# A change to a kernel

A Trainium2 kernel in raw Bass. Each change is traced through the code before it is run; then its result is given, and at the end why.

## The inputs

From the reference program:

~~~python
kernel_name = 'mk_prb_d1_jaxref_r8_18a394'
~~~

The reference program's inputs, by name, type and shape:

~~~text
L0_attn_x: float32 [8, 512, 128]
L0_attn_c_attn_w: float32 [384, 128]
L0_attn_c_attn_b: float32 [384]
L0_attn_q2l_w: float32 [32, 8]
L0_attn_q2l_b: float32 [32]
L0_attn_kv2l_w: float32 [32, 8]
L0_attn_kv2l_b: float32 [32]
L0_attn_l2o_w: float32 [8, 32]
L0_attn_l2o_b: float32 [8]
L0_attn_wqk_w: float32 [32, 32]
L0_attn_wqk_b: float32 [32]
L0_attn_cproj_w: float32 [128, 128]
L0_attn_cproj_b: float32 [128]
L0_ffn_router_w: float32 [7, 128]
L0_ffn_routing_bias: float32 [7]
L0_ffn_sw1: float32 [352, 128]
L0_ffn_sw2: float32 [128, 352]
L0_ffn_sw3: float32 [352, 128]
L0_ffn_ew1: float32 [7, 352, 128]
L0_ffn_ew2: float32 [7, 128, 352]
L0_ffn_ew3: float32 [7, 352, 128]
~~~

## The kernel

This version passes the check below. Parts that the changes do not touch are left out, as marked.

~~~python
import numpy as np
import concourse.bass as bass
from concourse import mybir
from contextlib import ExitStack
F32 = mybir.dt.float32
F32R = mybir.dt.float32r
BF16 = mybir.dt.bfloat16
I32 = mybir.dt.int32
U32 = mybir.dt.uint32
ALU = mybir.AluOpType
ACT = mybir.ActivationFunctionType
AX = mybir.AxisListType
B, T, C = 8, 512, 128
H = 16
HD = C // H
L = 32
I = 352
E = 7
P = 128
N = B * T
NT = N // P
HG = P // L
G_PER_PAIR = H // HG
PAIRS = B // 2
PT = 2 * T
QT = T // P
STEPS = PAIRS * H
GROUPS = STEPS // HG
SLOTS = 5
SBANKS = 3
KROWS = 3 * L
SROWS = KROWS + 2
VW = HD + 1
VB = H + 2
PW = [T - P * j for j in range(QT)]
PCOLS = T + P
IC = [P, P, I - 2 * P]
TC = 512
TT = TC // P
CHUNKS = N // TC
CW = C + 2
YRING = 4
ETILES = NT + E - 1
ETABLE = ETILES + 2
# ... lines 45 to 50 stand in the diff
def columns(**widths):
    at, out = 0, {}
    for name, w in widths.items():
        out[name] = slice(at, at + w)
        at += w
    return out, at
EARLY, EARLY_W = columns(ident=P, wvr=VB * HD)
# ... lines 58 to 60 left out
LATE, LATE_W = columns(cosr=T, sinr=T, mask=T, wqk=P, wqk_b=1, lat_b=4)
def packed(table, width, **parts):
    out = np.zeros((P, width), np.float32)
    for name, where in table.items():
        part = np.asarray(parts[name], np.float32)
# ... lines 66 to 71 left out
def shape_constants():
# ... lines 73 to 82 left out
    return {
# ... lines 84 to 93 left out
        "tileno": np.broadcast_to(np.arange(ETABLE, dtype=np.float32), (P, ETABLE)),
    }
def build(nc, d, out):
    ctx = ExitStack()
    with ctx:
        def keep(name, shape, dt):
# ... lines 100 to 114 stand in the diff
                return attn_stack.enter_context(nc.sbuf_tensor(name, shape, dt))
            late = sb("late", [P, LATE_W], F32)
# ... lines 117 to 126 stand in the diff
        def sb(name, shape, dt):
            return tmp.enter_context(nc.sbuf_tensor(name, shape, dt))
        x = sb("x", [P, XRING, TT, C], F32)
        xn = sb("xn", [P, NT, CW], F32)
# ... lines 131 to 165 left out
        before, cnt, nt_e, end_e, off_e = (sb(name, [P, E], F32) for name in ("before", "cnt", "nt_e", "end_e",
                                                                             "off_e"))
        tot = pr
        tk1, tk2, tq1, tq2 = (dkq[:, kind, 1, :].bitcast(F32) for kind in range(4))
        ident, wvr = early[:, EARLY["ident"]], early[:, EARLY["wvr"]]
# ... lines 171 to 219 left out
        XT, VBK, HB, QB, SY, FB = bank[0:2], bank[2:4], bank[0:4], bank[4:6], bank[6], bank[7]
        X3 = d["x"].rearrange("(t p) c -> p t c", p=P)
        with nc.Block() as block:
            @block.sync
            def _(sp):
                for s, i in enumerate(ORDER):
                    if s >= XRING:
                        sp.wait_ge(xn_ready, TT * (s - XRING + 1))
                        sp.wait_ge(stats_ready, s - XRING + 1)
                    sp.dma_start(x[:, i % XRING, :, :], X3[:, TT * i:TT * (i + 1), :]).then_inc(x_in[i], 16)
                    if s == XRING - 1:
                        sp.dma_start(shared[:], d["shared"]).then_inc(shared_in, 16)
                sp.dma_start(wl2_raw[:], d["wl2"]).then_inc(wl2_in, 16)
                sp.dma_start(late[:], d["late"]).then_inc(late_in, 16)
                def store_base(c):
                    sp.wait_ge(so_added, c + 1)
                    sp.dma_start(out[TC * c:TC * (c + 1), :].rearrange("(t p) c -> p t c", p=P),
                                 x[:, c % XRING, :, :]).then_inc(base_out[c % XRING], 16)
                def reload(c):
                    sp.wait_ge(base_out[c % XRING], 16)
                    sp.dma_start(x[:, c % XRING, :, :], X3[:, TT * c:TT * (c + 1), :]).then_inc(x_again[c % XRING], 16)
                for c in range(CHUNKS):
                    cols = slice(TC * c, TC * (c + 1))
                    sp.wait_ge(qk_high, 2 * c + 2)
                    sp.wait_ge(qk_low, 2 * c + 2)
                    if c == 2:
                        sp.wait_ge(latent_out, 64)
                    for hl, tile in enumerate((qkH, qkL)):
                        sp.dma_start(latent[hl, :, :, cols].rearrange("k c n -> c k n"), tile[:].bitcast(F32)
                                     ).then_inc(latent_out, 16)
                    if c == 2:
                        for G in range(2):
                            for r, hl in enumerate((0, 0, 1)):
                                sp.dma_start(stk[L * r:L * (r + 1), G, :, :].bitcast(F32),
                                             latent[hl, :, L * G:L * (G + 1), 0:PT].rearrange("k i n -> i k n")
                                             ).then_inc(stk_set, 16)
                    if c:
                        store_base(c - 1)
                    if 2 <= c < 2 + XRING:
                        reload(c - 2 + XRING)
                store_base(CHUNKS - 1)
                sp.wait_ge(latent_out, 32 * CHUNKS)
                for i in range(XRING):
                    sp.wait_ge(base_out[i], 32)
                sp.wait_ge(late_in, 16)
                sp.wait_ge(stk_set, 96)
# ... lines 266 to 450 left out
                def split_product(out_, wH, wL, aH, aL):
                    nc.tensor.matmul(out_, wH, aH, start=True, stop=False)
                    nc.tensor.matmul(out_, wH, aL, start=False, stop=False)
                    return nc.tensor.matmul(out_, wL, aH, start=False, stop=True)
# ... lines 455 to 528 left out
            def _(dve):
# ... lines 530 to 702 left out
                def shared_add(c):
# ... lines 704 to 706 left out
                    for t in range(TT * c, TT * (c + 1)):
                        row = x[:, c % XRING, t % TT, :]
                        last = nc.vector.scalar_tensor_tensor(row, SY[:, C * (t % TT):C * (t % TT + 1)],
# ... lines 710 to 713 left out
                for c in range(CHUNKS):
# ... lines 715 to 724 left out
                    shared_gate(c, 2)
                    rope(c, 2)
                    route(c, 3)
# ... lines 728 to 739 stand in the diff
    yT = sb("yT", [C, QT * P], F32)
    xres = sb("xres", [P, 2 * QT, C], F32)
    scratch = sb("scratch", [P, 2, T], BF16)
# ... lines 743 to 748 stand in the diff
    S = bank[0:SBANKS]
    ST = bank[SBANKS:SBANKS + 2]
    Y, PA, M = bank[5], bank[6], bank[7]
    MXT = M[0:2 * QT, 0:P]
    y_clear, ones_set = sem("y_clear"), sem("ones_set")
    stk_in = [sem(f"stk_in{i}") for i in range(2)]
    pa_ready, pa_used = sem("pa_ready"), sem("pa_used")
    k_added, q_added, kh_ready, kl_ready = sem("k_added"), sem("q_added"), sem("kh_ready"), sem("kl_ready")
    wq_ready, qh_ready, qf_ready, ql_ready = sem("wq_ready"), sem("qh_ready"), sem("qf_ready"), sem("ql_ready")
    filled = [sem(f"filled{i}") for i in range(SLOTS)]
    mx_in = [sem(f"mx_in{i}") for i in range(2)]
    s_ready, s_max = sem("s_ready"), sem("s_max")
    mxT_ready, mxT_high, mxT_copied = sem("mxT_ready"), sem("mxT_high"), sem("mxT_copied")
    st_ready, exp_done, cut_done, pv_done = sem("st_ready"), sem("exp_done"), sem("cut_done"), sem("pv_done")
# ... lines 763 to 768 stand in the diff
    def live(G):
        return 1 <= G < GROUPS
    def latent_product(n):
        if n % 2 == 0 and (n + 8) % HG == 0 and live((n + 8) // HG):
            return (n + 8) // HG, 0
        if n % 2 == 0 and (n + 6) % HG == 0 and live((n + 6) // HG):
            return (n + 6) // HG, 1
        return None, None
    def turn_part(n):
        pair, part = (n - 20) // H, (n - 20) % H
# ... lines 779 to 787 left out
    with nc.Block() as block:
        @block.sync
        def _(sp):
            for n in range(FIRST, LAST):
                m = n + 1
                if 0 <= m < STEPS:
                    sp.wait_ge(mxT_copied, m + 1)
                    for hl in range(2):
                        sp.dma_start(KQ[KROWS + hl:KROWS + hl + 1, 1, m % SLOTS, :].bitcast(F32),
                                     mxT[:, m % 2, hl, :].bitcast(F32)).then_inc(mx_in[m % 2], 16)
                m = n + 4
                if 0 <= m < STEPS:
                    g, h, slot = m // HG, m % HG, m % SLOTS
                    if h == 0 and g:
                        sp.wait_ge(kl_ready, 2 * g)
                        sp.wait_ge(qh_ready, 2 * g)
                        sp.wait_ge(ql_ready, 2 * g)
                    if m >= SLOTS:
                        sp.wait_ge(st_ready, 8 * (m - SLOTS) + 8)
                    rows = slice(L * h, L * (h + 1))
# ... lines 808 to 816 stand in the diff
                sp.dma_start(out[rows, :].rearrange("(p t) c -> p t c", t=QT),
                             xres[:, QT * half:QT * (half + 1), :]).then_inc(mixed_out, 16)
        @block.gpsimd
        def _(pool):
            nc.gpsimd.memset(KQ[KROWS:P, 0, :, :].bitcast(F32), -1.0).then_inc(ones_set, 1)
            pool.wait_ge(ones_set, 1)
            def add_k(G, f):
                half = slice(T * f, T * (f + 1))
                pool.wait_ge(pa_used, 8 * (G - 1) + 2 * f + 2)
                nc.gpsimd.tensor_tensor(tk1[:, half], tk1[:, half], tk2[:, half], ALU.add).then_inc(k_added, 1)
            def add_q(G, f):
                half = slice(T * f, T * (f + 1))
                pool.wait_ge(pa_used, 8 * (G - 1) + 4 + 2 * f + 2)
                nc.gpsimd.tensor_tensor(tq1[:, half], tq1[:, half], tq2[:, half], ALU.add).then_inc(q_added, 1)
            def low_k(G, f):
                half = slice(T * f, T * (f + 1))
                pool.wait_ge(kh_ready, 2 * (G - 1) + f + 1)
                nc.gpsimd.tensor_tensor(dkq[:, KL, G % 2, half], tk1[:, half], dkq[:, KH, G % 2, half].bitcast(F32),
                                        ALU.subtract).then_inc(kl_ready, 1)
            def low_q(G, f):
                half = slice(T * f, T * (f + 1))
                pool.wait_ge(qf_ready, 2 * (G - 1) + f + 1)
                nc.gpsimd.tensor_tensor(dkq[:, QL, G % 2, half], tq2[:, half], dkq[:, QH, G % 2, half].bitcast(F32),
# ... lines 840 to 853 stand in the diff
                        step = min(PW[slot], PCOLS - PW[slot])
                        diag = prob[:, n % 4, slot, 0:2 * step].rearrange("p (b k) -> p b k", b=2)[:, :, 0:P]
# ... lines 856 to 862 stand in the diff
                half = slice(T * f, T * (f + 1))
                act.wait_ge(k_added, 2 * (G - 1) + f + 1)
                if G >= 2 and f == 0:
                    for m in range(HG * (G - 2), HG * (G - 1)):
                        act.wait_ge(filled[m % SLOTS], 48 * (m // SLOTS + 1))
                nc.scalar.copy(dkq[:, KH, G % 2, half], tk1[:, half]).then_inc(kh_ready, 1)
            def load_latents(G, r):
                pair, g = G // G_PER_PAIR, G % G_PER_PAIR
                if G >= 3 and r == 0:
                    act.wait_ge(pa_ready, 8 * (G - 2))
# ... lines 873 to 882 stand in the diff
                    act.dma_start(out[PT * pair:PT * (pair + 1), :].rearrange("(f p t) c -> p f (t c)", f=2, t=QT),
                                 xres[:].rearrange("p (f t) c -> p f (t c)", f=2)).then_inc(mixed_out, 16)
                if n % H == 9 and 0 <= n < STEPS:
                    pair = n // H
                    if pair:
                        act.wait_ge(mixed_out, 16 * pair)
# ... lines 889 to 891 left out
                for i in range(8):
# ... lines 893 to 903 left out
                    if i == 0 and 0 <= m < STEPS:
# ... lines 905 to 907 left out
                        nc.scalar.copy(mxT[:, m % 2, 0, :], MXT).then_inc(mxT_high, 1)
                    pair = values_of(n)
                    if i == 7 and n % 2 == 1 and pair is not None:
                        act.wait_ge(pv_done, pair + 1)
                        if pair:
                            act.wait_ge(z_ready, pair)
                        nc.scalar.copy(ysb[:], Y[:]).then_inc(y_copied, 1)
                    pair, f = turn_part(n)
                    if i == 3 and pair is not None:
# ... lines 917 to 923 stand in the diff
                        half = slice(T * wf, T * (wf + 1))
                        act.wait_ge(wq_ready, 2 * (wG - 1) + wf + 1)
                        nc.scalar.activation(dkq[:, QH, wG % 2, half], M[:], ACT.Identity, bias=wqk_b
                                             ).then_inc(qh_ready, 1)
# ... lines 928 to 939 stand in the diff
            def m_free():
                for key, s in (("mx", mxT_copied), ("z", z_used), ("yt", ynT_copied), ("o", o_added),
                               ("wq", qf_ready)):
                    if issued[key]:
                        pe.wait_ge(s, issued[key])
            def value_round(pair, j, first, final):
                batches, head = 2 * pair // H, 2 * pair % H
                if first:
                    if pair:
                        pe.wait_ge(y_copied, pair)
# ... lines 950 to 953 left out
                for b in range(2):
                    cell, at = prob_at(b, j)
                    for hp in range(2):
                        q = 2 * b + hp
                        last = nc.tensor.matmul(Y[L * q:L * q + VW, c0:T],
# ... lines 959 to 961 left out
                if final:
                    last.then_inc(pv_done, 1)
            def project(G, part, ab):
                f = part % 2
                kd = 2 - 2 * (part // 2) + ab
                use = 8 * (G - 1) + 2 * part + ab
                if part == 0 and ab == 0 and G >= 2:
                    pe.wait_ge(stk_in[G % 2], 48 * (G // 2))
                if use:
# ... lines 971 to 978 stand in the diff
                        for b in range(2):
                            q = QT - 1 - key_tile(b, slot)
                            w = max(P * (q + 1), 2 * P)
                            k = 8 * m + 2 * slot + b
                            if slot == 0 and b == 0:
                                pe.wait_ge(filled[m % SLOTS], 48 * (m // SLOTS + 1))
                            if k >= SBANKS:
                                pe.wait_ge(s_max, k - SBANKS + 1)
# ... lines 987 to 1014 left out
                    if slot == 1 and pair is not None:
                        m_free()
                        for t in range(QT):
                            last = nc.tensor.transpose(M[:, P * t:P * (t + 1)], yn[:, pair % 2, QT * f + t, :], ident)
# ... lines 1019 to 1028 left out
                    if slot == 1 and pair is not None:
                        pe.wait_ge(y_copied, pair + 1)
                        m_free()
                        Z = M[:].rearrange("p (b q c) -> p q b c", b=2, q=QT)
                        for q in range(QT):
                            last = nc.tensor.transpose(Z[:, q], ysb[:, P * q:P * (q + 1)], ident)
                        last.then_inc(z_ready, 1)
                        issued["z"] += 1
                    pair, f = out_part(n)
# ... lines 1038 to 1044 stand in the diff
                    pair = values_of(n)
                    if (n % 2, slot) == (0, 1) and pair is not None:
                        value_round(pair, 2, True, False)
                    if (n % 2, slot) == (0, 3) and pair is not None:
                        value_round(pair, 3, False, False)
                    if (n % 2, slot) == (1, 0) and pair is not None:
# ... lines 1051 to 1071 stand in the diff
            def rope(G, part, ab):
                f = part % 2
                half = slice(T * f, T * (f + 1))
                t1, t2 = ((tk1, tk2), (tq1, tq2))[part // 2]
                kd = 2 - 2 * (part // 2) + ab
                if G > 1 and part // 2 == 0 and ab == 0:
                    dve.wait_ge(kl_ready, 2 * (G - 2) + f + 1)
                if G > 1 and part // 2 == 1 and ab == 0:
                    dve.wait_ge(wq_ready, 2 * (G - 2) + f + 1)
                    dve.wait_ge(ql_ready, 2 * (G - 2) + f + 1)
# ... lines 1082 to 1090 stand in the diff
                        q = QT - 1 - key_tile(b, i // 2)
                        w = P * (q + 1)
                        k = 8 * m + i
                        dve.wait_ge(s_ready, k + 1)
                        if k >= 2:
                            dve.wait_ge(s_max, k - 1)
# ... lines 1097 to 1108 left out
                    if i == 7 and pair is not None:
                        dve.wait_ge(out_ready, 2 * pair + f + 1)
                        dve.wait_ge(xres_in, 16 * (pair + 1))
                        rows = xres[:, QT * f:QT * (f + 1), :].rearrange("p t c -> p (t c)")
# ... lines 1113 to 1116 left out
                    if i == 5 and pair is not None:
                        Z = M[:].rearrange("p (t h c) -> p t h c", t=2 * QT, h=2)
# ... lines 1119 to 1121 left out
                        batches, head = 2 * pair // H, 2 * pair % H
                        if head == 0 and batches >= 2:
                            dve.wait_ge(ynT_ready, 2 * (batches - 1))
                        o = yn[:, batches % 2, :, HD * head:HD * (head + 2)].rearrange("p t (h d) -> p t h d", h=2)
# ... lines 1126 to 1309 stand in the diff
    for h in range(n):
        out[h * a:(h + 1) * a, h * b:(h + 1) * b] = w
    return out
def kernel(L0_attn_x, L0_attn_c_attn_w, L0_attn_c_attn_b, L0_attn_q2l_w, L0_attn_q2l_b, L0_attn_kv2l_w,
# ... lines 1314 to 1332 left out
    w13 = np.concatenate([a(L0_ffn_ew1), a(L0_ffn_ew3)], axis=1).transpose(2, 0, 1)
    w2 = np.zeros((E, 3 * P, C), np.float32)
    w2[:, :I] = a(L0_ffn_ew2).transpose(0, 2, 1)
    k = shape_constants()
    arrays = {
# ... lines 1338 to 1350 left out
        "wl2": np.tile(kinds, (3, 1, 1)),
# ... lines 1352 to 1363 left out
~~~

## The check

Each version is built for the chip and then run in the instruction-level simulator with its race detector on. The run must end, and the outputs must be finite and agree with the reference within bounds. A version can fail by a data race, a semaphore race, a deadlock, NaN or inf, wrong values, a read of memory that it has not written, or a refusal by the build. The simulator fills memory that was never written with NaN and refuses most reads of bytes that still belong to an earlier tile.

## Change 1, to the kernel above

~~~diff
--- before.py
+++ after.py
@@ -45,6 +45,8 @@
 MASKED = -3.0e38
 SCALE = float(L) ** -0.5
 FIRST, LAST = -7, STEPS + 4
+XL, XV = 5, 3
+XW = ETABLE // XL
 KH, KL, QH, QL = range(4)
 XRING = 4
 ORDER = list(range(XRING, CHUNKS)) + list(range(XRING))
@@ -100,15 +102,18 @@
             return ctx.enter_context(nc.sbuf_tensor(name, shape, dt))
         def sem(name):
             return ctx.enter_context(nc.semaphore(name))
+        def under(*parts):
+            with ExitStack() as below:
+                return [below.enter_context(nc.sbuf_tensor(*part)) for part in parts]
         bank = [ctx.enter_context(nc.psum_tensor(f"bank{i}", [P, 512], F32)) for i in range(8)]
         latent = nc.dram_tensor("latent", [2, 2, C, N], F32, kind="Internal").ap()
         sorted_x = nc.dram_tensor("sorted_x", [ETABLE * P, CW], F32, kind="Internal").ap()
         early = keep("early", [P, EARLY_W], F32)
         tile_expert = keep("tile_expert", [P, ETABLE], I32)
         const_row = keep("const_row", [P, C], F32)
+        w13, = under(("w13", [C, E, 2 * I], F32))
+        w13L, = under(("w13L", [C, E, 2 * I], F32R))
         dkq = keep("dkq", [P, 4, 2, PT], F32R)
-        w13 = dkq[:].rearrange("p k g n -> p (k g n)")[:, 0:E * 2 * I].bitcast(F32).rearrange("p (e i) -> p e i", e=E)
-        w13_in, mixed_out = sem("w13_in"), sem("mixed_out")
         attn_stack = ExitStack()
         with attn_stack:
             def sb(name, shape, dt):
@@ -117,10 +122,12 @@
             wout = sb("wout", [C, C], F32)
             wl2 = sb("wl2", [KROWS, 4, P], F32R)
             v_all = sb("v_all", [P, NT, VB, VW], F32)
+            w13H, w2 = under(("w13H", [C, E, 2 * I], F32R), ("w2", [P, E, 3, C], F32))
             stk = sb("stk", [KROWS, 2, 2, PT], F32R)
+            turns = [sb(name, [P, PT], F32) for name in ("tk1", "tk2", "tq1", "tq2")]
             prologue(nc, d, bank, sem, early, tile_expert, const_row, wout, wl2, v_all, late, stk, dkq, latent, sorted_x, out)
-            attention(nc, d, bank, sem, sb, early, late, wout, wl2, v_all, stk, dkq, w13, w13_in, mixed_out, latent, out)
-        experts(nc, d, bank, sem, early, w13, w13_in, mixed_out, tile_expert, const_row, sorted_x, out)
+            attention(nc, d, bank, sem, sb, early, late, wout, wl2, v_all, stk, turns, dkq, (w13, w13H, w13L, w2),
+                      latent, tile_expert, const_row, sorted_x, out, under)
 def prologue(nc, d, bank, sem, early, tile_expert, const_row, wout, wl2, v_all, late, stk, dkq, latent, sorted_x, out):
     tmp = ExitStack()
     with tmp:
@@ -728,12 +735,13 @@
                     if c:
                         shared_add(c - 1)
                 shared_add(CHUNKS - 1)
-def attention(nc, d, bank, sem, sb, early, late, wout, wl2, v_all, stk, dkq, w13, w13_in, mixed_out, latent, out):
+def attention(nc, d, bank, sem, sb, early, late, wout, wl2, v_all, stk, turns, dkq, expert_weights, latent, tile_expert,
+              const_row, sorted_x, out, under):
+    _, g1 = under(("before_g1", [P, (SLOTS - 1) * PT], F32), ("g1", [P, 2, I], F32))
+    _, gg = under(("before_gg", [P, (2 * SLOTS - 1) * PT], F32), ("gg", [P, 2, I], F32))
     KQ = sb("KQ", [P, 2, SLOTS, PT], F32R)
-    tk1 = sb("tk1", [P, PT], F32)
-    tk2 = sb("tk2", [P, PT], F32)
-    tq1 = sb("tq1", [P, PT], F32)
-    tq2 = sb("tq2", [P, PT], F32)
+    tk1, tk2, tq1, tq2 = turns
+    w13, w13H, w13L, w2 = expert_weights
     prob = sb("prob", [P, 4, QT, PCOLS], F32)
     ysb = sb("ysb", [P, T], F32)
     yn = sb("yn", [P, 2, 2 * QT, C], F32)
@@ -743,6 +751,16 @@
     mx = sb("mx", [P, 2, 2 * QT], F32)
     mxT = sb("mxT", [2 * QT, 2, 2, P], F32R)
     rz = sb("rz", [P, 2 * QT, 2], F32)
+    xs_late = sb("xs_late", [P, (XL - XV) * XW, CW], F32)
+    xsH = sb("xsH", [C, 2, P], F32R)
+    xsL = sb("xsL", [C, 2, P], F32R)
+    token = sb("token", [P, ETILES], U32)
+    ye = sb("ye", [P, YRING, C], F32)
+    old_v = v_all[:].rearrange("p t b w -> p (t b w)")
+    xs_early = old_v[:, 0:XV * XW * CW].rearrange("p (t c) -> p t c", c=CW)
+    gT = old_v[:, XV * XW * CW:XV * XW * CW + 6 * P].rearrange("p (s k t) -> p s k t", s=2, k=3)
+    def xs(t):
+        return xs_early[:, t] if t < XV * XW else xs_late[:, t - XV * XW]
     ident = early[:, EARLY["ident"]]
     cosr, sinr, mask = late[:, LATE["cosr"]], late[:, LATE["sinr"]], late[:, LATE["mask"]]
     wqk, wqk_b, lat_b = late[:, LATE["wqk"]], late[:, LATE["wqk_b"]], late[:, LATE["lat_b"]]
@@ -763,6 +781,16 @@
     y_copied, z_ready, rz_ready, z_used = sem("y_copied"), sem("z_ready"), sem("rz_ready"), sem("z_used")
     ynT_ready, ynT_copied, out_ready, o_added = sem("ynT_ready"), sem("ynT_copied"), sem("out_ready"), sem("o_added")
     xres_in = sem("xres_in")
+    mixed_out, w13_in, w2_in = sem("mixed_out"), sem("w13_in"), sem("w2_in")
+    xs_in = [sem(f"xs_in{i}") for i in range(XL)]
+    w_high, w_low = sem("w_high"), sem("w_low")
+    xsT_ready, xs_high, xs_low = sem("xsT_ready"), sem("xs_high"), sem("xs_low")
+    h_ready, silu_done, gate_done = sem("h_ready"), sem("silu_done"), sem("gate_done")
+    gT_ready, gT_copied, ye_ready, ye_copied = sem("gT_ready"), sem("gT_copied"), sem("ye_ready"), sem("ye_copied")
+    tokens_ready = sem("tokens_ready")
+    scattered = [sem(f"scattered{i}") for i in range(2)]
+    XT, YE, GT = bank[4], bank[5], bank[6:8]
+    xs_rows = sorted_x.rearrange("(t p) c -> p t c", p=P)
     def chunk(n):
         k = n - FIRST
         return 1 + k // HG, k % HG
@@ -808,9 +836,6 @@
                     for r, parts in enumerate((slice(KH, QH + 1, 2), slice(KH, QL + 1, 3), slice(KL, QH + 1))):
                         sp.dma_start(KQ[L * r:L * (r + 1), :, slot, :].bitcast(F32),
                                      dkq[rows, parts, g % 2, :].bitcast(F32)).then_inc(filled[slot], 16)
-            for m in range(STEPS - HG, STEPS):
-                sp.wait_ge(filled[m % SLOTS], 48 * (m // SLOTS + 1))
-            sp.dma_start(w13, d["w13"]).then_inc(w13_in, 16)
             for half in range(2):
                 sp.wait_ge(o_added, 2 * (PAIRS - 1) + half + 1)
                 rows = slice(PT * (PAIRS - 1) + T * half, PT * (PAIRS - 1) + T * (half + 1))
@@ -840,14 +865,14 @@
                                         ALU.subtract).then_inc(ql_ready, 1)
             WORK = {(0, -1): (add_q, 1, 1), (0, 1): (low_k, 1, 1), (1, 1): (add_k, 0, 0), (1, 2): (low_q, 1, 0),
                     (2, -1): (low_q, 1, 1), (2, 0): (add_k, 0, 1), (3, -1): (add_q, 0, 0), (3, 2): (low_k, 0, 0)}
-            def work(n, slot):
+            def turn(n, slot):
                 G, part = chunk(n)
                 if (part, slot) in WORK:
                     op, back, f = WORK[part, slot]
                     if live(G - back):
                         op(G - back, f)
             for n in range(FIRST, LAST):
-                work(n, -1)
+                turn(n, -1)
                 for slot in range(QT):
                     if 0 <= n < STEPS:
                         pool.wait_ge(exp_done, 8 * n + 2 * slot + 2)
@@ -856,7 +881,17 @@
                         nc.gpsimd.affine_select(out=diag, in_=diag, compare_op=ALU.is_ge, fill=0.0, base=0,
                                                 pattern=[[0, 2], [1, P]], channel_multiplier=-1
                                                 ).then_inc(cut_done, 1)
-                    work(n, slot)
+                    turn(n, slot)
+            pool.wait_ge(mixed_out, 16 * (PAIRS + 1))
+            for t in range(ETILES):
+                pool.wait_ge(tokens_ready, t // XW + 1)
+                pool.wait_ge(ye_copied, t + 1)
+                if t >= 2:
+                    pool.wait_ge(scattered[t % 2], 16 * (t // 2))
+                pool.indirect_dma_start(out, bass.IndirectOffsetOnAxis(token[:, t:t + 1], 0), ye[:, t % YRING, :],
+                                        None, compute_op=ALU.add).then_inc(scattered[t % 2], 16)
+            for i in range(2):
+                pool.wait_ge(scattered[i], 16 * (ETILES // 2))
         @block.scalar
         def _(act):
             def high_k(G, f):
@@ -873,10 +908,45 @@
                 act.dma_start(stk[L * r:L * (r + 1), G % 2, :, :].bitcast(F32),
                              latent[(0, 0, 1)[r], :, L * g:L * (g + 1), PT * pair:PT * (pair + 1)
                                     ].rearrange("k i n -> i k n")).then_inc(stk_in[G % 2], 16)
+            def copy_xT(t):
+                act.wait_ge(xsT_ready, t + 1)
+                if t >= 2:
+                    act.wait_ge(h_ready, t - 1)
+                nc.scalar.copy(xsH[:, t % 2, :], XT[:, P * (t % 2):P * (t % 2 + 1)]).then_inc(xs_high, 1)
+            def silu(t):
+                act.wait_ge(h_ready, t + 1)
+                if t >= 2:
+                    act.wait_ge(gate_done, t - 1)
+                nc.scalar.activation(g1[:, t % 2, :], bank[2 * (t % 2)][:, 0:I], ACT.Silu).then_inc(silu_done, 1)
+            def load_rows(i):
+                if i == 0:
+                    act.wait_ge(pv_done, H // 2 * (PAIRS - 1))
+                act.dma_start((xs_early[:, XW * i:XW * (i + 1)] if i < XV else
+                               xs_late[:, XW * (i - XV):XW * (i + 1 - XV)]), xs_rows[:, XW * i:XW * (i + 1), :]
+                              ).then_inc(xs_in[i], 16)
+            def load_w2():
+                act.wait_ge(pa_ready, 8 * GROUPS - 8)
+                act.wait_ge(kl_ready, 2 * GROUPS - 2)
+                act.wait_ge(wq_ready, 2 * GROUPS - 2)
+                act.wait_ge(ql_ready, 2 * GROUPS - 2)
+                act.dma_start(w2[:], d["w2"]).then_inc(w2_in, 16)
+            def load_w13():
+                for m in range(STEPS - HG, STEPS):
+                    act.wait_ge(filled[m % SLOTS], 48 * (m // SLOTS + 1))
+                act.dma_start(w13[:], d["w13"]).then_inc(w13_in, 16)
             for n in range(FIRST, LAST):
                 G, part = chunk(n)
                 if part < 3 and live(G + 1):
                     load_latents(G + 1, part)
+                if n in (53, 54, 55, 56, 57):
+                    load_rows(n - 53)
+                if n == 58:
+                    load_w2()
+                if n == 61:
+                    load_w13()
+                if n == STEPS:
+                    copy_xT(0)
+                    copy_xT(1)
                 if n % H == 8 and 0 <= n - H < STEPS:
                     pair = n // H - 1
                     act.wait_ge(o_added, 2 * pair + 2)
@@ -917,7 +987,8 @@
                         act.wait_ge(ynT_ready, 2 * pair + f + 1)
                         if 2 * pair + f:
                             act.wait_ge(out_ready, 2 * pair + f)
-                        nc.scalar.copy(yT[:], M[:]).then_inc(ynT_copied, 1)
+                        nc.scalar.copy(yT[:].rearrange("c (t p) -> c t p", t=QT), M[:].rearrange("c (p t) -> c t p", t=QT)
+                                       ).then_inc(ynT_copied, 1)
                     if part == 3 and i in (3, 6) and live(G):
                         high_k(G, (3, 6).index(i))
                     if wG is not None and i == 5:
@@ -928,12 +999,17 @@
                     if wG is not None and i == 6:
                         half = slice(T * wf, T * (wf + 1))
                         nc.scalar.activation(tq2[:, half], M[:], ACT.Identity, bias=wqk_b).then_inc(qf_ready, 1)
-            for half in range(2):
-                act.wait_ge(ynT_ready, 2 * (PAIRS - 1) + half + 1)
-                if half == 0:
-                    act.wait_ge(out_ready, 2 * (PAIRS - 1))
-                    act.wait_ge(kl_ready, 2 * GROUPS - 2)
-                nc.scalar.copy((yT, tk1)[half][:, 0:T], (PA, ST[0])[half][:]).then_inc(ynT_copied, 1)
+            for t in range(ETILES):
+                silu(t)
+                if t + 2 < ETILES:
+                    copy_xT(t + 2)
+                if t == 0:
+                    for half in range(2):
+                        act.wait_ge(ynT_ready, 2 * (PAIRS - 1) + half + 1)
+                        if half == 0:
+                            act.wait_ge(out_ready, 2 * (PAIRS - 1))
+                        nc.scalar.copy((yT, ysb)[half][:].rearrange("c (t p) -> c t p", t=QT),
+                                       bank[2 + half][:].rearrange("c (p t) -> c t p", t=QT)).then_inc(ynT_copied, 1)
         @block.tensor
         def _(pe):
             issued = {"mx": 0, "z": 0, "yt": 0, "o": 0, "wq": 0}
@@ -971,8 +1047,62 @@
                     pe.wait_ge(pa_used, use)
                 nc.tensor.matmul(PA[:], wl2[:, kd, :], stk[:, G % 2, 1 - part // 2, T * f:T * (f + 1)], start=True,
                                  stop=True).then_inc(pa_ready, 1)
+            def split_product(out_, wH, wL, aH, aL):
+                nc.tensor.matmul(out_, wH, aH, start=True, stop=False)
+                nc.tensor.matmul(out_, wH, aL, start=False, stop=False)
+                return nc.tensor.matmul(out_, wL, aH, start=False, stop=True)
+            def x_transpose(t):
+                if t % XW == 0:
+                    pe.wait_ge(xs_in[t // XW], 16)
+                if t == 0:
+                    pe.wait_ge(exp_done, 8 * STEPS)
+                if t >= 2:
+                    pe.wait_ge(xs_low, t - 1)
+                nc.tensor.transpose(XT[:, P * (t % 2):P * (t % 2 + 1)], xs(t)[:, 0:C], ident).then_inc(xsT_ready, 1)
+            def expert_of(t):
+                return pe.value_load(tile_expert[0:1, t:t + 1], min_val=0, max_val=E - 1)
+            e_of = {}
+            def hidden(t):
+                if t == 0:
+                    pe.wait_ge(w_low, E)
+                    e_of[0] = expert_of(0)
+                e = e_of[t]
+                pe.wait_ge(xs_low, t + 1)
+                if t >= 2:
+                    pe.wait_ge(gate_done, t - 1)
+                for half in range(2):
+                    cols = slice(I * half, I * (half + 1))
+                    last = split_product(bank[2 * (t % 2) + half][:, 0:I], xsH[:, t % 2, :], xsL[:, t % 2, :],
+                                         w13H[:, bass.ds(e, 1), cols], w13L[:, bass.ds(e, 1), cols])
+                last.then_inc(h_ready, 1)
+                if t + 1 < ETILES:
+                    e_of[t + 1] = expert_of(t + 1)
+            def gate_transpose(u):
+                pe.wait_ge(gate_done, u + 1)
+                if u >= 2:
+                    pe.wait_ge(gT_copied, u - 1)
+                for k in range(3):
+                    last = nc.tensor.transpose(GT[u % 2][0:IC[k], P * k:P * (k + 1)],
+                                               gg[:, u % 2, P * k:P * k + IC[k]], ident)
+                last.then_inc(gT_ready, 1)
+            def last_product(u):
+                if u == 0:
+                    pe.wait_ge(w2_in, 16)
+                pe.wait_ge(gT_copied, u + 1)
+                if u >= 1:
+                    pe.wait_ge(ye_copied, u)
+                for k in range(3):
+                    last = nc.tensor.matmul(YE[:, P * (u % 2):P * (u % 2 + 1)], gT[0:IC[k], u % 2, k, :],
+                                            w2[0:IC[k], bass.ds(e_of[u], 1), k, :], start=(k == 0),
+                                            stop=(k == 2), skip_group_check=True)
+                last.then_inc(ye_ready, 1)
             for n in range(FIRST, LAST):
                 G, part = chunk(n)
+                if n == STEPS:
+                    x_transpose(0)
+                    x_transpose(1)
+                if n == STEPS + 2:
+                    hidden(0)
                 for slot in range(QT):
                     if 0 <= n + 2 < STEPS:
                         m = n + 2
@@ -1038,7 +1168,7 @@
                     if slot == 3 and pair is not None:
                         m_free()
                         for t in range(QT):
-                            last = nc.tensor.matmul(M[:, C * t:C * (t + 1)], yT[:, t:T:QT], wout[:],
+                            last = nc.tensor.matmul(M[:, C * t:C * (t + 1)], yT[:, P * t:P * (t + 1)], wout[:],
                                                     start=True, stop=True, skip_group_check=True)
                         last.then_inc(out_ready, 1)
                         issued["o"] += 1
@@ -1051,21 +1181,31 @@
                         value_round(pair, 1, False, False)
                     if (n % 2, slot) == (1, 2) and pair is not None:
                         value_round(pair, 0, False, True)
+            x_transpose(2)
             pe.wait_ge(z_used, STEPS // 2)
-            pe.wait_ge(pa_used, 8 * GROUPS - 8)
-            pe.wait_ge(exp_done, 8 * STEPS)
-            pe.wait_ge(s_max, 8 * STEPS)
             for half in range(2):
                 for t in range(QT):
-                    last = nc.tensor.transpose((PA, ST[0])[half][:, P * t:P * (t + 1)],
+                    last = nc.tensor.transpose(bank[2 + half][:, P * t:P * (t + 1)],
                                                yn[:, (PAIRS - 1) % 2, QT * half + t, :], ident)
                 last.then_inc(ynT_ready, 1)
+            gate_transpose(0)
             for half in range(2):
                 pe.wait_ge(ynT_copied, 2 * (PAIRS - 1) + half + 1)
                 for t in range(QT):
-                    last = nc.tensor.matmul(S[half][:, C * t:C * (t + 1)], (yT, tk1)[half][:, t:T:QT],
+                    last = nc.tensor.matmul((Y, M)[half][:, C * t:C * (t + 1)], (yT, ysb)[half][:, P * t:P * (t + 1)],
                                             wout[:], start=True, stop=True, skip_group_check=True)
                 last.then_inc(out_ready, 1)
+            hidden(1)
+            x_transpose(3)
+            pe.wait_ge(o_added, 2 * PAIRS)
+            for t in range(2, ETILES + 2):
+                if t < ETILES:
+                    hidden(t)
+                if t + 2 < ETILES:
+                    x_transpose(t + 2)
+                if t <= ETILES:
+                    gate_transpose(t - 1)
+                last_product(t - 2)
         @block.vector
         def _(dve):
             nc.vector.memset(Y[:], 0.0).then_inc(y_clear, 1)
@@ -1082,9 +1222,29 @@
                 dve.wait_ge(pa_ready, 8 * (G - 1) + 2 * part + ab + 1)
                 nc.vector.scalar_tensor_tensor((t1, t2)[ab][:, half], PA[:], lat_b[:, kd:kd + 1], (cosr, sinr)[ab],
                                                ALU.add, ALU.mult).then_inc(pa_used, 1)
+            def low_xT(t):
+                dve.wait_ge(xs_high, t + 1)
+                if t >= 2:
+                    dve.wait_ge(h_ready, t - 1)
+                nc.vector.tensor_tensor(xsL[:, t % 2, :], XT[:, P * (t % 2):P * (t % 2 + 1)],
+                                        xsH[:, t % 2, :].bitcast(F32), ALU.subtract).then_inc(xs_low, 1)
+            def split_expert(e):
+                if e == 0:
+                    dve.wait_ge(w13_in, 16)
+                    dve.wait_ge(pa_ready, 8 * GROUPS - 8)
+                    dve.wait_ge(kl_ready, 2 * GROUPS - 2)
+                nc.vector.tensor_copy(w13H[:, e, :], w13[:, e, :]).then_inc(w_high, 1)
+                dve.wait_ge(w_high, e + 1)
+                nc.vector.tensor_tensor(w13L[:, e, :], w13[:, e, :], w13H[:, e, :].bitcast(F32), ALU.subtract
+                                        ).then_inc(w_low, 1)
+            SPLIT = {(62, 2): 0, (62, 4): 1, (62, 6): 2, (63, 1): 3, (63, 3): 4, (63, 5): 5, (64, 1): 6}
             for n in range(FIRST, LAST):
                 G, part = chunk(n)
                 for i in range(8):
+                    if (n, i) in SPLIT:
+                        split_expert(SPLIT[n, i])
+                    if n == STEPS + 1 and i < 2:
+                        low_xT(i)
                     if 0 <= n + 2 < STEPS:
                         m = n + 2
                         b = i % 2
@@ -1126,184 +1286,41 @@
                         nc.vector.tensor_tensor(o, Z[:, :, :, 0:HD], rz[:].unsqueeze(3).to_broadcast([P, 2 * QT, 2, HD]),
                                                 ALU.mult).then_inc(z_used, 1)
             dve.wait_ge(xres_in, 16 * PAIRS)
-            for half in range(2):
-                dve.wait_ge(out_ready, 2 * (PAIRS - 1) + half + 1)
-                rows = xres[:, QT * half:QT * (half + 1), :].rearrange("p t c -> p (t c)")
-                nc.vector.tensor_tensor(rows, rows, S[half][:], ALU.add).then_inc(o_added, 1)
-def experts(nc, d, bank, sem, early, w13, w13_in, mixed_out, tile_expert, const_row, sorted_x, out):
-    tmp = ExitStack()
-    with tmp:
-        def sb(name, shape, dt):
-            return tmp.enter_context(nc.sbuf_tensor(name, shape, dt))
-        w2 = sb("w2", [P, E, 3, C], F32)
-        xs = sb("xs", [P, ETABLE, CW], F32)
-        token = sb("token", [P, ETILES], U32)
-        w13H = sb("w13H", [C, E, 2 * I], F32R)
-        w13L = sb("w13L", [C, E, 2 * I], F32R)
-        xsH = sb("xsH", [C, 2, P], F32R)
-        xsL = sb("xsL", [C, 2, P], F32R)
-        g1 = sb("g1", [P, 2, I], F32)
-        gg = sb("gg", [P, 2, I], F32)
-        gT = sb("gT", [P, 2, 3, P], F32)
-        ye = sb("ye", [P, YRING, C], F32)
-        ident = early[:, EARLY["ident"]]
-        XL = 5
-        XW = ETABLE // XL
-        xs_in, w2_in = [sem(f"xs_in{i}") for i in range(XL)], sem("w2_in")
-        w_high, w_low = sem("w_high"), [sem("w_low_dve"), sem("w_low_pool")]
-        xsT_ready, xs_high, xs_low = sem("xsT_ready"), sem("xs_high"), sem("xs_low")
-        h_ready, silu_done, gate_done = sem("h_ready"), sem("silu_done"), sem("gate_done")
-        gT_ready, gT_copied, y_ready, y_copied = (sem("gT_ready"), sem("gT_copied"), sem("ye_ready"),
-                                                  sem("ye_copied"))
-        tokens_ready = sem("tokens_ready")
-        scattered = [sem(f"scattered{i}") for i in range(2)]
-        XT, Y, GT = bank[4], bank[5], bank[6:8]
-        ON_POOL = [e for e in range(E) if e % 3 == 2]
-        ON_DVE = [e for e in range(E) if e % 3 != 2]
-        xs_rows = sorted_x.rearrange("(t p) c -> p t c", p=P)
-        with nc.Block() as block:
-            @block.sync
-            def _(sp):
-                for i in range(XL):
-                    sp.dma_start(xs[:, XW * i:XW * (i + 1), :], xs_rows[:, XW * i:XW * (i + 1), :]
-                                 ).then_inc(xs_in[i], 16)
-                    if i == 0:
-                        sp.dma_start(w2[:], d["w2"]).then_inc(w2_in, 16)
-            @block.gpsimd
-            def _(pool):
-                for e in ON_POOL:
-                    pool.wait_ge(w_high, e + 1)
-                    nc.gpsimd.tensor_tensor(w13L[:, e, :], w13[:, e, :], w13H[:, e, :].bitcast(F32), ALU.subtract
-                                            ).then_inc(w_low[1], 1)
-                pool.wait_ge(mixed_out, 16 * (PAIRS + 1))
-                for t in range(ETILES):
-                    pool.wait_ge(tokens_ready, t // XW + 1)
-                    pool.wait_ge(y_copied, t + 1)
+            for t in range(ETILES + 2):
+                if t < ETILES:
+                    dve.wait_ge(silu_done, t + 1)
                     if t >= 2:
-                        pool.wait_ge(scattered[t % 2], 16 * (t // 2))
-                    pool.indirect_dma_start(out, bass.IndirectOffsetOnAxis(token[:, t:t + 1], 0), ye[:, t % YRING, :],
-                                            None, compute_op=ALU.add).then_inc(scattered[t % 2], 16)
-                for i in range(2):
-                    pool.wait_ge(scattered[i], 16 * (ETILES // 2))
-            @block.scalar
-            def _(act):
-                def copy_xT(t):
-                    act.wait_ge(xsT_ready, t + 1)
-                    if t >= 2:
-                        act.wait_ge(h_ready, t - 1)
-                    nc.scalar.copy(xsH[:, t % 2, :], XT[:, P * (t % 2):P * (t % 2 + 1)]).then_inc(xs_high, 1)
-                act.wait_ge(w13_in, 16)
-                for e in range(E):
-                    nc.scalar.copy(w13H[:, e, :], w13[:, e, :]).then_inc(w_high, 1)
-                for t in range(2):
-                    copy_xT(t)
-                for t in range(ETILES):
-                    act.wait_ge(h_ready, t + 1)
-                    if t >= 2:
-                        act.wait_ge(gate_done, t - 1)
-                    nc.scalar.activation(g1[:, t % 2, :], bank[2 * (t % 2)][:, 0:I], ACT.Silu).then_inc(silu_done, 1)
-                    if t + 2 < ETILES:
-                        copy_xT(t + 2)
-            @block.tensor
-            def _(pe):
-                def split_product(out_, wH, wL, aH, aL):
-                    nc.tensor.matmul(out_, wH, aH, start=True, stop=False)
-                    nc.tensor.matmul(out_, wH, aL, start=False, stop=False)
-                    return nc.tensor.matmul(out_, wL, aH, start=False, stop=True)
-                def x_transpose(t):
-                    if t % XW == 0:
-                        pe.wait_ge(xs_in[t // XW], 16)
-                    if t >= 1:
-                        pe.wait_ge(xs_low, t)
-                    nc.tensor.transpose(XT[:, P * (t % 2):P * (t % 2 + 1)], xs[:, t, 0:C], ident
-                                        ).then_inc(xsT_ready, 1)
-                x_transpose(0)
-                x_transpose(1)
-                pe.wait_ge(w_low[0], len(ON_DVE))
-                pe.wait_ge(w_low[1], len(ON_POOL))
-                def expert_of(t):
-                    return pe.value_load(tile_expert[0:1, t:t + 1], min_val=0, max_val=E - 1)
-                e_of = {0: expert_of(0)}
-                for t in range(ETILES + 2):
-                    if t < ETILES:
-                        e = e_of[t]
-                        pe.wait_ge(xs_low, t + 1)
-                        if t >= 2:
-                            pe.wait_ge(gate_done, t - 1)
-                        for half in range(2):
-                            cols = slice(I * half, I * (half + 1))
-                            last = split_product(bank[2 * (t % 2) + half][:, 0:I], xsH[:, t % 2, :], xsL[:, t % 2, :],
-                                                 w13H[:, bass.ds(e, 1), cols], w13L[:, bass.ds(e, 1), cols])
-                        last.then_inc(h_ready, 1)
-                    if t + 1 < ETILES:
-                        e_of[t + 1] = expert_of(t + 1)
-                    if t + 2 < ETILES:
-                        x_transpose(t + 2)
-                    if 1 <= t <= ETILES:
-                        u = t - 1
-                        pe.wait_ge(gate_done, u + 1)
-                        if u >= 2:
-                            pe.wait_ge(gT_copied, u - 1)
-                        for k in range(3):
-                            last = nc.tensor.transpose(GT[u % 2][0:IC[k], P * k:P * (k + 1)],
-                                                       gg[:, u % 2, P * k:P * k + IC[k]], ident)
-                        last.then_inc(gT_ready, 1)
-                    if t >= 2:
-                        u = t - 2
-                        if u == 0:
-                            pe.wait_ge(w2_in, 16)
-                        pe.wait_ge(gT_copied, u + 1)
-                        if u >= 1:
-                            pe.wait_ge(y_copied, u)
-                        for k in range(3):
-                            last = nc.tensor.matmul(Y[:, P * (u % 2):P * (u % 2 + 1)], gT[0:IC[k], u % 2, k, :],
-                                                    w2[0:IC[k], bass.ds(e_of[u], 1), k, :], start=(k == 0),
-                                                    stop=(k == 2), skip_group_check=True)
-                        last.then_inc(y_ready, 1)
-            @block.vector
-            def _(dve):
-                def low_xT(t):
-                    dve.wait_ge(xs_high, t + 1)
-                    if t >= 2:
-                        dve.wait_ge(h_ready, t - 1)
-                    nc.vector.tensor_tensor(xsL[:, t % 2, :], XT[:, P * (t % 2):P * (t % 2 + 1)],
-                                            xsH[:, t % 2, :].bitcast(F32), ALU.subtract).then_inc(xs_low, 1)
-                for e in ON_DVE:
-                    dve.wait_ge(w_high, e + 1)
-                    nc.vector.tensor_tensor(w13L[:, e, :], w13[:, e, :], w13H[:, e, :].bitcast(F32), ALU.subtract
-                                            ).then_inc(w_low[0], 1)
-                low_xT(0)
-                low_xT(1)
-                for t in range(ETILES + 2):
-                    if t < ETILES:
-                        dve.wait_ge(silu_done, t + 1)
-                        if t >= 2:
-                            dve.wait_ge(gT_ready, t - 1)
-                        nc.vector.tensor_tensor(gg[:, t % 2, :], g1[:, t % 2, :], bank[2 * (t % 2) + 1][:, 0:I],
-                                                ALU.mult).then_inc(gate_done, 1)
-                    if t % XW == 0:
-                        last = min(t + XW, ETILES)
-                        dve.wait_ge(xs_in[t // XW], 16)
-                        nc.vector.tensor_copy(token[:, t:last], xs[:, t:last, C + 1]).then_inc(tokens_ready, 1)
-                    if t + 2 < ETILES:
-                        low_xT(t + 2)
-                    if t >= 2:
-                        u = t - 2
-                        dve.wait_ge(y_ready, u + 1)
-                        if u >= YRING:
-                            dve.wait_ge(scattered[u % 2], 16 * ((u - YRING) // 2 + 1))
-                        nc.vector.scalar_tensor_tensor(ye[:, u % YRING, :], Y[:, P * (u % 2):P * (u % 2 + 1)],
-                                                       xs[:, u, C:C + 1], const_row[:], ALU.mult, ALU.add
-                                                       ).then_inc(y_copied, 1)
-                    if 1 <= t <= ETILES:
-                        u = t - 1
-                        dve.wait_ge(gT_ready, u + 1)
-                        if u >= 2:
-                            dve.wait_ge(y_ready, u - 1)
-                        nc.vector.tensor_copy(gT[:, u % 2, 0:2, :].rearrange("p k t -> p (k t)"),
-                                              GT[u % 2][:, 0:2 * P])
-                        nc.vector.tensor_copy(gT[0:IC[2], u % 2, 2, :], GT[u % 2][0:IC[2], 2 * P:3 * P]
-                                              ).then_inc(gT_copied, 1)
+                        dve.wait_ge(gT_ready, t - 1)
+                    nc.vector.tensor_tensor(gg[:, t % 2, :], g1[:, t % 2, :], bank[2 * (t % 2) + 1][:, 0:I], ALU.mult
+                                            ).then_inc(gate_done, 1)
+                if t % XW == 0:
+                    last = min(t + XW, ETILES)
+                    rows = (xs_early[:, t:last] if t < XV * XW else xs_late[:, t - XV * XW:last - XV * XW])
+                    dve.wait_ge(xs_in[t // XW], 16)
+                    nc.vector.tensor_copy(token[:, t:last], rows[:, :, C + 1]).then_inc(tokens_ready, 1)
+                if t + 2 < ETILES:
+                    low_xT(t + 2)
+                if t == 0:
+                    for half in range(2):
+                        dve.wait_ge(out_ready, 2 * (PAIRS - 1) + half + 1)
+                        rows = xres[:, QT * half:QT * (half + 1), :].rearrange("p t c -> p (t c)")
+                        nc.vector.tensor_tensor(rows, rows, (Y, M)[half][:], ALU.add).then_inc(o_added, 1)
+                if t >= 2:
+                    u = t - 2
+                    dve.wait_ge(ye_ready, u + 1)
+                    if u >= YRING:
+                        dve.wait_ge(scattered[u % 2], 16 * ((u - YRING) // 2 + 1))
+                    nc.vector.scalar_tensor_tensor(ye[:, u % YRING, :], YE[:, P * (u % 2):P * (u % 2 + 1)],
+                                                   xs(u)[:, C:C + 1], const_row[:], ALU.mult, ALU.add
+                                                   ).then_inc(ye_copied, 1)
+                if 1 <= t <= ETILES:
+                    u = t - 1
+                    dve.wait_ge(gT_ready, u + 1)
+                    if u >= 2:
+                        dve.wait_ge(ye_ready, u - 1)
+                    nc.vector.tensor_copy(gT[:, u % 2, 0:2, :].rearrange("p k t -> p (k t)"), GT[u % 2][:, 0:2 * P])
+                    nc.vector.tensor_copy(gT[0:IC[2], u % 2, 2, :], GT[u % 2][0:IC[2], 2 * P:3 * P]
+                                          ).then_inc(gT_copied, 1)
 def block_diagonal(w, n):
     a, b = w.shape
     out = np.zeros((n * a, n * b), w.dtype)
~~~

### Trace

1. Hunks in order.
- Constants: `XL, XV = 5, 3`; NT = 32, ETILES = 38, ETABLE = 40, so `XW = 8`. STEPS = 64, GROUPS = 16, LAST = 68.
- `under`: allocates and frees at once, so the tensor lies under the next allocation. `w13`, `w13L` lie under `dkq`.
- `w13H`, `w2` lie under `stk` and `turns`; `experts` is no longer called.
- `attention`: `g1`, `gg` under `KQ`; `xs_early`, `gT` are views of `v_all`; new `xs_late`, `xsH`, `xsL`, `token`, `ye`.
- New semaphores; `XT` = bank 4 (also `ST[1]`), `YE` = bank 5 (`Y`), `GT` = banks 6, 7 (`PA`, `M`).
- Sync: the `w13` load leaves. Pool: rename, plus the scatter loop.
- Scalar: `copy_xT`, `silu`, three loaders, permuted `yT` copy, new tail on banks 2, 3.
- Tensor: expert helpers, calls at n = 64 and 66, contiguous `yT` operand, new tail.
- Vector: `low_xT`, `split_expert`, expert loop; `experts` deleted.

2. Addresses from `under`. `w13` and `w13L` come from two separate calls, the first freed before the second, so both start where `dkq` starts: 7·704·4 = 19712 bytes inside 32768. `w13L[:, e] = w13[:, e] - w13H[:, e]` is then an exact in-place update, after `dve.wait_ge(w_high, e + 1)`. `w13H` takes bytes 0–19712 from the start of `stk`, `w2` takes 19712–30464; `stk` is 0–16384, `tk1` to 20480, `tk2` to 24576, `tq1` to 28672, `tq2` to 32768. How the simulator treats freed handles is not printed; no verdict rests on it.

3. Are the old owners finished? `load_w2` waits `pa_ready` 120, `kl_ready`, `wq_ready`, `ql_ready` 30: the last readers of `tk1` (`low_k`), `tq1` and `tq2` (`low_q`) for group 15. `split_expert(0)` waits `pa_ready` 120 (last `stk` read) and `kl_ready` 30. `load_w13` at n = 61 waits `filled` for m = 60..63; sync issues m = 63 at its n = 59, after `st_ready` 8·58+8. The `st_ready` producer lines are left out. These waits cover the readers that are printed.

4. `v_all` reuse. `old_v` holds 32·18·9 = 5184 floats, 162 per tile. `xs_early` is floats 0–3120 (tiles 0–19), `gT` is 3120–3888 (tiles 19–23). `load_rows(0)` waits `pv_done` 8·3 = 24, which ends batches 0–5, tiles 0–23. The remaining value rounds read tiles 24–31, from float 3888 on. The fit is exact. Rows 24–39 go to `xs_late`, 16 rows, a fresh tensor.

5. `g1` starts at 4·1024 floats, the K side of slot 4 (last step m = 59); `gg` at 9·1024, the Q side of slot 4. `silu(0)` waits `h_ready` 1, issued at n = 66, long after step 59's matmuls. The Trainium skill's TensorE page states that matmuls start and complete in program order, which closes this.

6. Bank 4, first use. `x_transpose(0)` has `pe.wait_ge(exp_done, 8 * STEPS)` = 512. On ScalarE, `copy_xT(0)` and `copy_xT(1)` stand at the head of n = 64, waiting `xsT_ready`. Pool waits `exp_done` 8n+2·slot+2 in trip n; the exp lines of ScalarE are left out. If step 63's exps issue in trip 63, the count reaches 512 before `copy_xT(0)`. No cycle is visible in the printed lines.

7. Bank 4, second transpose. The removed code had `if t >= 1: pe.wait_ge(xs_low, t)`. The new code has `if t >= 2: pe.wait_ge(xs_low, t - 1)`. Run by hand:
- t = 0: waits `xs_in[0]` 16 and `exp_done` 512, writes `XT[:, 0:128]`, `xsT_ready` = 1.
- t = 1: 1 % 8 ≠ 0, t ≠ 0, t < 2, so no wait at all; writes `XT[:, 128:256]`.
- `copy_xT(0)`: waits only `xsT_ready` ≥ 1, reads `XT[:, 0:128]`.

Does anything order `copy_xT(0)` with `x_transpose(1)`? TensorE waits on neither `xs_high` nor `xs_low`, and ScalarE waits for 1, not 2. Both touch bank 4 on all 128 partitions. The Trainium skill's PSUM page states that two engines on one bank and quadrant collide even at disjoint columns, and that guards go by bank, not by address. The pair is unordered on every schedule.

8. Middle and last trips of the same pattern. `x_transpose(11)` follows `hidden(9)`, which waited `xs_low` 10 (`low_xT(9)` done), and itself waits `xs_low` 10. `copy_xT(10)` and `low_xT(10)` read bank 4 columns 0–128 and produce `xs_low` 11, which TensorE awaits only in `hidden(10)`, after `x_transpose(11)`. `gate_transpose(8)` and `last_product(7)` between the two transposes wait `gate_done` 9, `gT_copied` 8, `ye_copied` 7; VectorE raises these before `low_xT(10)`, which sits in its trip 8 after `gate_done` 9. So transpose 11 is free to overlap the readers of tile 10. The same holds for t = 37 against tile 36. The conflict recurs through the loop.

9. Tail banks. `hidden(0)` at n = 66 writes banks 0, 1 (`S`); the `s_max` wait of the old tail is removed, but `xs_low` 1 comes from VectorE trip 65, after its score maxima of trips up to 61. The tail transposes write bank 2 (`S[2]`) after `z_used` 32 and bank 3 (`ST[0]`) after `exp_done` 512. The out products into `Y` and `M` follow `z_used` 32, which follows `y_copied`. `ysb` is overwritten after `ynT_ready` 8, behind the `Z` transposes on TensorE. `gate_transpose(0)` writes bank 6 after `gate_done` 1, later on VectorE than every `rope`. `hidden(1)` follows `ynT_copied` 8. `GT[1]` = `M` and `YE` = `Y` come after `o_added` 8. All ordered.

10. Cycle check on the tail. ScalarE: `silu(0)`, `copy_xT(2)` (needs `x_transpose(2)`, which needs `xs_low` 1, given at trip 65), then the `yT` copies. VectorE trip 0: gate, tokens, `low_xT(2)`, then `out_ready` 7 and 8; TensorE gives these after `gate_transpose(0)` and `ynT_copied`. Every producer precedes its consumer's block. The token copy runs at t = 0, 8, 16, 24, 32, five increments for pool's largest wait, 37 // 8 + 1 = 5.

11. `yT` layout. The old operand was `yT[:, t:T:QT]`; the copy now moves column p·4+t to t·128+p, and the operand `yT[:, P * t:P * (t + 1)]` holds the same columns. Values are unchanged. `split_expert` writes float32r from VectorE, as `low_xT` did before in the same form.

12. Space per partition, in bytes, from printed shapes: `late` 6676, `dkq` 32768, `v_all` 20736, `stk` 16384, `turns` 16384, `KQ` 40960, `prob` 40960, `ysb`/`yn`/`yT`/`xres`/`scratch` 18432, `wl2`/`wout`/`mxT` 4608, `early` 1088, new tensors 12568, small ones about 800: about 212400. The active size is 229376, and about 208 KiB with the descriptor scratch reserved; the sum is under both, narrowly under the second. The prologue now sits above 16384 more bytes of `turns`; its tensors are partly left out, so that total cannot be formed.

13. Weighing. The aliases and tail banks close on printed waits. A refusal for space is possible but not shown by the printed sizes. The loosened wait in `x_transpose` leaves a TensorE write to bank 4 unordered with ScalarE's and VectorE's reads of that bank, first at n = 64 and again in later trips. That is certain from the printed lines and is expected to be reported as a PSUM bank conflict, a data race, before any value comparison.

Verdict before the run: it fails with a data race (chance of passing: 17 in 100).

### Result

The version failed with a data race.

~~~text
PsumBankConflict: PSUM bank conflict (core 0): Activation READ(bank4) and the earlier PE WRITE(bank4) both use PSUM bank 4, partitions 0-31, and nothing orders them: the earlier instruction is PE instruction #2279 and engine Activation is only synchronized with PE instructions through #2278.
Prior Instruction I-8793 :  PE Matmult out=[dt.float32@bank4_set+128:[[512, 128], [1, 128]]] in=[dt.float32@early_set:[[272, 128], [1, 128]], dt.float32@v_all_set+130:[[5184, 128], [1, 128]]] start_tensor_calc=True stop_tensor_calc=True is_transpose=True tile_size=(128, 128) tile_position=(0, 0)  update:S[xsT_ready]++1
Current Instruction I-4615 : ACT TensorCopy wait:S[xsT_ready]>=1 out=[dt.float32r@xsH_set:[[256, 128], [1, 128]]] in=[dt.float32@bank4_set:[[512, 128], [1, 128]]]  update:S[xs_high]++1
~~~

## Trying a fix

Step 7 names it: PE #2279 is `x_transpose(1)` (`bank4_set+128`), and Activation's `copy_xT(0)` waits only `xsT_ready` 1, hence #2278. Step 8 covers later tiles. To try: both first transposes, both copies, both subtractions in order, then `xs_low` t.

~~~diff
--- before.py
+++ after.py
@@ -910,5 +910,5 @@
                                     ].rearrange("k i n -> i k n")).then_inc(stk_in[G % 2], 16)
             def copy_xT(t):
-                act.wait_ge(xsT_ready, t + 1)
+                act.wait_ge(xsT_ready, max(t + 1, 2))
                 if t >= 2:
                     act.wait_ge(h_ready, t - 1)
@@ -1058,5 +1058,5 @@
                     pe.wait_ge(exp_done, 8 * STEPS)
                 if t >= 2:
-                    pe.wait_ge(xs_low, t - 1)
+                    pe.wait_ge(xs_low, t)
                 nc.tensor.transpose(XT[:, P * (t % 2):P * (t % 2 + 1)], xs(t)[:, 0:C], ident).then_inc(xsT_ready, 1)
             def expert_of(t):
@@ -1224,5 +1224,5 @@
                                                ALU.add, ALU.mult).then_inc(pa_used, 1)
             def low_xT(t):
-                dve.wait_ge(xs_high, t + 1)
+                dve.wait_ge(xs_high, max(t + 1, 2))
                 if t >= 2:
                     dve.wait_ge(h_ready, t - 1)
~~~

Tiles 0 and 1 pass through bank 4 as transposes, then ScalarE copies, then VectorE subtractions; from tile 2 each transpose follows the previous subtraction. `x_transpose(t + 2)` needs `low_xT(t + 1)`, in VectorE's trip t - 1, whose inputs come from earlier TensorE trips, so no cycle appears. Space is unchanged. The remaining risk is a second fault later in the tail, among the aliases or in left-out lines, which the early stop hid. Chance of passing: 75 in 100.

The patched version passed the check.

The patched version passed, so the order supplied is enough in the simulator; it was not run on a chip. The patch cures the fault: each reader of bank 4 is ordered against the next transpose. The wait for `xs_high` 2 also puts `copy_xT(1)` before `low_xT(0)`, two reads of bank 4 by different engines that change 1 left unordered. It gives up the loosened `xs_low` wait and any overlap of `copy_xT(0)` with `x_transpose(1)`, and keeps the first two transposes together. No run tested an edit alone.

## Why change 1 failed

The rule comes from the Trainium skill's page "PSUM — Partial Sum Buffer": two engines on one bank and quadrant at once collide whatever their columns. A chip would be harmed whenever the two overlap (not run). Before the change, `x_transpose` waited `xs_low` t from t = 1 on, and `low_xT(t - 1)` raised that count only after waiting for `copy_xT(t - 1)`, so both readers were done.

The trace in hindsight. Step 7 decided it. Step 8's recurrence holds by the printed waits (not run); the patched version closes it with `pe.wait_ge(xs_low, t)`.

One sentence in step 8 is false: VectorE raises `gate_done` 9, `gT_copied` 8, `ye_copied` 7 "before `low_xT(10)`". Of these, only `gate_done` 9 comes earlier. The sentence also names the wrong calls: `gate_transpose(8)` and `last_product(7)` both issue after `x_transpose(11)`. Between the two transposes, besides `hidden(9)`, stand `gate_transpose(7)`, waiting `gate_done` 8 and `gT_copied` 6, and `last_product(6)`, waiting `gT_copied` 7 and `ye_copied` 6; VectorE raises all of these by the end of its trip 7, before `low_xT(10)`. The conclusion stands.

Steps 3, 6 and 12 rested on left-out lines, and step 2 left `under` open. The build fitted, settling space; the patched version keeps the aliases and the `exp_done` wait and passes, settling those in the simulator only.

To carry over. When a change relaxes the wait before a TensorE write into one half of a PSUM bank, check that every ScalarE and VectorE access to the other half is covered by the remaining wait or is itself ordered after that write, and that the accesses of those two engines stay ordered with each other, running the first two trips by hand. Halves of one bank on the same partitions do not form a double buffer.
